# A change to a kernel

A Trainium2 kernel in raw Bass. Each change is traced through the code before it is run; then its result is given, and at the end why.

## The inputs

The reference program's inputs, by name, type and shape:

~~~text
x: float32 [8, 256, 128]
itok_B_0_7: int32 [8]
itok_B_0_3: int32 [8]
L0_cond_wi: float32 [512, 128]
L0_cond_wo: float32 [128, 512]
L0_cond_common_wi_a: float32 [16, 128]
L0_cond_common_wi_b: float32 [512, 16]
L0_cond_common_wo_a: float32 [16, 512]
L0_cond_common_wo_b: float32 [128, 16]
L0_cond_experts_wi_a: float32 [8, 16, 128]
L0_cond_experts_wi_b: float32 [8, 512, 16]
L0_cond_experts_wo_a: float32 [8, 16, 512]
L0_cond_experts_wo_b: float32 [8, 128, 16]
L0_ffn_Wg: float32 [4, 128, 4]
L0_ffn_bg: float32 [4, 4]
L0_ffn_W1: float32 [4, 128, 512]
L0_ffn_b1: float32 [4, 512]
L0_ffn_W2: float32 [4, 512, 128]
L0_ffn_b2: float32 [4, 128]
L1_cond_lora_A: float32 [4, 16, 128]
L1_cond_lora_B: float32 [4, 128, 16]
L1_cond_lang_embed: float32 [4, 128]
L1_ffn_w1_w: float32 [512, 128]
L1_ffn_w1_s: float32 [512]
L1_ffn_w2_w: float32 [512, 128]
L1_ffn_w2_s: float32 [512]
L1_ffn_h1_w: float32 [512, 512]
L1_ffn_h1_s: float32 [512]
L1_ffn_h2_w: float32 [512, 512]
L1_ffn_h2_s: float32 [512]
L1_ffn_w3_w: float32 [128, 512]
L1_ffn_w3_s: float32 [128]
~~~

## The kernel

This version passes the check below.

~~~python
from contextlib import ExitStack
import concourse.bass as bass
from concourse import mybir
ACT = mybir.ActivationFunctionType
ALU = mybir.AluOpType
AX_X = mybir.AxisListType.X
F32 = mybir.dt.float32
F32R = mybir.dt.float32r
I32 = mybir.dt.int32
P = 128
BATCHES, SEQ, D = 8, 256, 128
TOKENS = BATCHES * SEQ
CHUNK = 512
CHUNKS = TOKENS // CHUNK
PER_CHUNK = CHUNK // SEQ
F = 512
FC = F // P
RANK = 16
LORA_EXPERTS, LANGS = 8, 4
COND_ALPHA = 2.0
EXPERTS, ROUNDS = 4, 4
STEPS = CHUNKS * EXPERTS
BLOCKS = CHUNK // P
EARLY = 6
AHEAD = 4
LORA_W = D + F + F + D
MOE_AT = {0: [0], 1: [1], 2: [2], 3: [3], 4: [4], 5: [5], 6: [6, 7]}
FFN_PIECES = 3 + 2 * FC
WARM = 11
RING = 6
MOE_PIECES = 2 * EXPERTS * F // F
V_B1, V_B2, V_S1, V_S2, V_H1, V_H2, V_S3, V_WG = 0, 16, 20, 24, 28, 32, 36, 37
V_N = V_WG + ROUNDS * EXPERTS
MERGES = 2 * BATCHES + 2
Y_COND = BATCHES
Y_MOE = Y_COND + ROUNDS * STEPS
ADD0 = 2
ADD_MOE = ADD0 + ROUNDS * STEPS
LO_MOE = 2 * ROUNDS * STEPS
Z_ALL = 2 * CHUNKS
GATE_OPS = 11
GATED, H1, H2, W3, PROJECT, MIXTURE = range(6)
FFN_UNITS = ([(GATED, 0, 0), (GATED, 0, 1), (MIXTURE, CHUNKS - 1, 0), (GATED, 0, 2), (GATED, 0, 3)]
             + [(GATED, c, f) for c in range(1, CHUNKS - 1) for f in range(FC)]
             + [(H1, 0, 0), (PROJECT, CHUNKS - 1, 0), (H1, 0, 1), (GATED, CHUNKS - 1, 0), (GATED, CHUNKS - 1, 1),
                (H1, 0, 2), (GATED, CHUNKS - 1, 2), (GATED, CHUNKS - 1, 3), (H1, 0, 3)]
             + [(H1, c, o) for c in range(1, CHUNKS) for o in range(FC)]
             + [(H2, 0, o) for o in range(FC)]
             + [u for c in range(1, CHUNKS) for u in [(H2, c, o) for o in range(FC)] + [(W3, c - 1, 0)]]
             + [(W3, CHUNKS - 1, 0)])
FFN_STAGES = ([(GATED, c) for c in range(CHUNKS - 1)] + [(PROJECT, CHUNKS - 1), (GATED, CHUNKS - 1)]
              + [(H1, c) for c in range(CHUNKS)] + [(H2, 0)]
              + [u for c in range(1, CHUNKS) for u in [(H2, c), (W3, c - 1)]] + [(W3, CHUNKS - 1)])
SLOTS = 5
def hidden_at(kind, c):
    return CHUNKS * kind + c
def wide_at(kind, c):
    return CHUNKS * (kind - H1) + c
def adaln_ffn(nc, x_t, batch_ids, cond_base, lora_all, lang_lora, lang_embed,
              moe_w, vecs, gate_bias, ffn_w, out_t):
    ctx = ExitStack()
    with ctx:
        def sb(name, shape, dt):
            return ctx.enter_context(nc.sbuf_tensor(name, shape, dt))
        def sem(name):
            return ctx.enter_context(nc.semaphore(name))
        x0 = sb("x0", [P, CHUNKS, CHUNK], F32)
        cur = sb("cur", [P, CHUNKS, CHUNK], F32)
        xhi = sb("xhi", [P, CHUNKS, CHUNK], F32R)
        xlo = sb("xlo", [P, CHUNKS, CHUNK], F32R)
        moe_hi = sb("moe_hi", [P, 2, EXPERTS * F], F32R)
        moe_lo = sb("moe_lo", [P, 2, EXPERTS * F], F32R)
        ffn_hi = sb("ffn_hi", [P, FFN_PIECES, F], F32R)
        ffn_lo = sb("ffn_lo", [P, FFN_PIECES, F], F32R)
        lang_hi = sb("lang_hi", [P, BATCHES, D], F32R)
        lang_lo = sb("lang_lo", [P, BATCHES, D], F32R)
        hid_hi = sb("hid_hi", [P, 3, FC, CHUNK], F32R)
        hid_lo = sb("hid_lo", [P, 3, FC, CHUNK], F32R)
        act_out = sb("act_out", [P, 2, 2, CHUNK], F32)
        cw_all = sb("cw_all", [P, 2, EXPERTS, CHUNK], F32)
        prod = sb("prod", [P, 2, CHUNK], F32)
        stage = sb("stage", [P, RING * F], F32)
        vec = sb("vec", [P, V_N], F32)
        low_max = sb("low_max", [P, FFN_PIECES], F32)
        low_row = sb("low_row", [P, 1], F32)
        low_any = sb("low_any", [P, 1], F32)
        emb = sb("emb", [P, BATCHES], F32)
        gbias = sb("gbias", [P, ROUNDS * EXPERTS], F32)
        ids = sb("ids", [1, 2 * BATCHES], I32)
        ident = sb("ident", [P, P], F32)
        upper = sb("upper", [P, EXPERTS, EXPERTS], F32)
        need = sb("need", [P, EXPERTS], F32)
        logit = sb("logit", [P, BLOCKS, EXPERTS], F32)
        beats = sb("beats", [P, BLOCKS, EXPERTS, EXPERTS], F32)
        beats_up = sb("beats_up", [P, BLOCKS, EXPERTS, EXPERTS], F32)
        net = sb("net", [P, BLOCKS, EXPERTS, EXPERTS], F32)
        wins = sb("wins", [P, BLOCKS, EXPERTS], F32)
        chosen = sb("chosen", [P, BLOCKS, EXPERTS], F32)
        top = sb("top", [P, BLOCKS], F32)
        below = sb("below", [P, BLOCKS, EXPERTS], F32)
        below_ch = sb("below_ch", [P, BLOCKS, EXPERTS], F32)
        second = sb("second", [P, BLOCKS], F32)
        half_gap = sb("half_gap", [P, BLOCKS, EXPERTS], F32)
        tanh_gap = sb("tanh_gap", [P, BLOCKS, EXPERTS], F32)
        cw_tok = sb("cw_tok", [P, EXPERTS, BLOCKS], F32)
        cw_row = sb("cw_row", [EXPERTS * BLOCKS, P], F32)
        cw_dram = nc.dram_tensor("cw_dram", [2, EXPERTS * CHUNK], F32).ap()
        base = cur[:, CHUNKS - 2:CHUNKS, :]
        lora = stage[:, 0:2 * LORA_W].rearrange("p (h n) -> p h n", h=2)
        lang_f = [at.rearrange("p h (b n) -> p (h b) n", n=2 * D) for at in (act_out[:, 0, :, :], prod[:])]
        merged = act_out[:, 1, :, :]
        mer_hi = ffn_hi[:, 0:2 * AHEAD, :].rearrange("p (b m) f -> p b m f", m=2)
        mer_lo = ffn_lo[:, 0:2 * AHEAD, :].rearrange("p (b m) f -> p b m f", m=2)
        moe_raw = cw_all[:].rearrange("p s e t -> p s (e t)")
        silu = stage[:, 0:FC * CHUNK].rearrange("p (f t) -> p f t", t=CHUNK)
        ffn_raw = stage[:].rearrange("p (i f) -> p i f", f=F)
        bank = ctx.enter_context(nc.psum_tensor("bank", [P, 8, CHUNK], F32))
        MERGE, GATE, LAST = 6, 7, 3
        x_in = [sem(f"x_in{c}") for c in range(CHUNKS)]
        ids_in, base_in, lang_in, small_in = (sem(n) for n in ("ids_in", "base_in", "lang_in", "small_in"))
        lora_in = [sem(f"lora_in{b}") for b in range(BATCHES)]
        moe_in = [sem(f"moe_in{i}") for i in range(4)]
        ffn_in = [sem(f"ffn_in{i}") for i in range(2)]
        const_done = sem("const_done")
        x0_hi, x0_split = sem("x0_hi"), sem("x0_split")
        merge_done = sem("merge_done")
        merge_free = sem("merge_free")
        mer_hi_done, mer_lo_done = sem("mer_hi_done"), sem("mer_lo_done")
        moe_hi_done, moe_lo_done = sem("moe_hi_done"), sem("moe_lo_done")
        cond_h_done = sem("cond_h_done")
        relu_hi, relu_lo = sem("relu_hi"), sem("relu_lo")
        cond_cur, cond_xhi = sem("cond_cur"), sem("cond_xhi")
        h_done = sem("h_done")
        g_done = sem("g_done")
        hi_done, lo_done = sem("hi_done"), sem("lo_done")
        y_done = sem("y_done")
        prod_done = sem("prod_done")
        add_done = sem("add_done")
        res_done = sem("res_done")
        xhi_done, xs_done = sem("xhi_done"), sem("xs_done")
        logit_done, gate_step, tanh_done = sem("logit_done"), sem("gate_step"), sem("tanh_done")
        cw_done, cw_turned, cw_copied, cw_stored = (
            sem(n) for n in ("cw_done", "cw_turned", "cw_copied", "cw_stored"))
        cw_ready = [sem(f"cw_ready{i}") for i in range(2)]
        ffn_hi_done, ffn_lo_done = sem("ffn_hi_done"), sem("ffn_lo_done")
        low_max_done, low_any_done = sem("low_max_done"), sem("low_any_done")
        proj_done, z_hi = sem("proj_done"), sem("z_hi")
        evac_done = sem("evac_done")
        gated_done, silu_done = sem("gated_done"), sem("silu_done")
        unit_done = sem("unit_done")
        o_done, gelu_done = sem("o_done"), sem("gelu_done")
        low_done = [sem(f"low_done{i}") for i in range(2)]
        out_done = sem("out_done")
        block = ctx.enter_context(nc.Block())
        def lora_rows(b):
            return slice(32 * (b % 4), 32 * (b % 4) + 2 * RANK)
        def merge_bank(m):
            return GATE if m < EARLY and m % 2 == 1 else MERGE
        def project_bank(c):
            return LAST if c == CHUNKS - 1 else GATE
        def gated_bank(c, f):
            return (0, 2, 6, 4)[f] if c < CHUNKS - 1 else FC + 2 * (f % 2)
        def out_bank(c):
            return FC - 1 + FC * (c % 2)
        def unsplit(t):
            return cw_all[:, t % 2, :, :] if t < CHUNKS else act_out[:].rearrange("p a b t -> p (a b) t")
        def l1_hidden(parts, mixture, t):
            if t % SLOTS < 3:
                return parts[:, t % SLOTS, :, :]
            return mixture[:, t % SLOTS - 3, :].rearrange("p (i t) -> p i t", t=CHUNK)
        def batch_cols(b):
            return slice(SEQ * (b % PER_CHUNK), SEQ * (b % PER_CHUNK) + SEQ)
        @block.sync
        def _(sp):
            sp.dma_start(ids[:], batch_ids).then_inc(ids_in, 16)
            sp.dma_start(x0[:, 0, :], x_t[:, 0:CHUNK]).then_inc(x_in[0], 16)
            sp.dma_start(base, cond_base).then_inc(base_in, 16)
            sp.wait_ge(ids_in, 16)
            for b in range(BATCHES):
                e = sp.value_load(ids[0:1, b:b + 1], min_val=0, max_val=LORA_EXPERTS - 1)
                sp.dma_start(lora[lora_rows(b), b // 4, :],
                             lora_all[bass.ds(e, 1), :, :].rearrange("e r n -> (e r) n")).then_inc(lora_in[b], 16)
                if b % 2 == 1 and b // 2 + 1 < CHUNKS:
                    c = b // 2 + 1
                    sp.dma_start(x0[:, c, :], x_t[:, c * CHUNK:(c + 1) * CHUNK]).then_inc(x_in[c], 16)
            sp.dma_start(vec[:], vecs).then_inc(small_in, 16)
            sp.dma_start(gbias[:], gate_bias.to_broadcast([P, ROUNDS * EXPERTS])).then_inc(small_in, 16)
            for b in range(BATCHES):
                e = sp.value_load(ids[0:1, BATCHES + b:BATCHES + b + 1], min_val=0, max_val=LANGS - 1)
                sp.dma_start(lang_f[b // 4][0:RANK, b % 4, :],
                             lang_lora[bass.ds(e, 1), :, :].rearrange("e r n -> (e r) n")).then_inc(lang_in, 16)
                sp.dma_start(emb[:, b:b + 1],
                             lang_embed[bass.ds(e, 1), :].rearrange("e d -> d e")).then_inc(lang_in, 16)
            def store_gate(slot, copied, read, stored):
                sp.wait_ge(cw_copied, copied)
                if read is not None:
                    sp.wait_ge(cw_ready[slot], read)
                sp.dma_start(cw_dram[slot:slot + 1, :].rearrange("s (r t) -> (s r) t", t=P), cw_row[:])\
                  .then_inc(cw_stored, 16)
                sp.wait_ge(cw_stored, stored)
            def broadcast_gate(slot):
                sp.dma_start(cw_all[:, slot, :, :].rearrange("p e t -> p (e t)"),
                             cw_dram[slot:slot + 1, :].to_broadcast([P, EXPERTS * CHUNK])).then_inc(cw_ready[slot], 16)
            for slot in range(2):
                store_gate(slot, slot + 1, None, 16 * slot + 16)
            sp.wait_ge(moe_lo_done, MOE_PIECES)
            for slot in range(2):
                broadcast_gate(slot)
            with sp.Fori(1, ROUNDS * CHUNKS // 2) as pair:
                read = sp.to_reg(16 * pair)
                counts = [(sp.to_reg(2 * pair + slot + 1), sp.to_reg(32 * pair + 16 * slot + 16),
                           sp.to_reg(2 * EXPERTS * pair + EXPERTS * (slot - 1) + ADD0)) for slot in range(2)]
                for slot, (copied, stored, gated) in enumerate(counts):
                    store_gate(slot, copied, read, stored)
                    sp.wait_ge(add_done, gated)
                    broadcast_gate(slot)
            for c in range(CHUNKS):
                sp.wait_ge(evac_done, Z_ALL + c + 1)
                sp.dma_start(out_t[:, c * CHUNK:(c + 1) * CHUNK], x0[:, c, :]).then_inc(out_done, 16)
            sp.wait_ge(out_done, 16 * CHUNKS)
        @block.gpsimd
        def _(pool):
            pool.memset(ident[:], 0.0).then_inc(const_done, 1)
            pool.memset(upper[:], 1.0).then_inc(const_done, 1)
            for i in range(EXPERTS):
                pool.memset(need[:, i:i + 1], 2.0 - i).then_inc(const_done, 1)
            pool.wait_ge(const_done, 2 + EXPERTS)
            pool.affine_select(out=ident[:], in_=ident[:], compare_op=ALU.not_equal, fill=1.0, base=0,
                               pattern=[[-1, P]], channel_multiplier=1).then_inc(const_done, 1)
            pool.affine_select(out=upper[:], in_=upper[:], compare_op=ALU.is_gt, fill=0.0, base=0,
                               pattern=[[-1, EXPERTS], [1, EXPERTS]], channel_multiplier=0).then_inc(const_done, 1)
            for b in range(-1, BATCHES):
                for m in range(2 * b + 5 if b >= 0 else 0, min(2 * b + 7, 2 * BATCHES)):
                    pool.wait_ge(mer_hi_done, m + 1)
                    pool.tensor_tensor(mer_lo[:, m // 2 % AHEAD, m % 2, :], merged[:, m % 2, :],
                                       mer_hi[:, m // 2 % AHEAD, m % 2, :].bitcast(F32), ALU.subtract)\
                        .then_inc(mer_lo_done, 1)
                for i in MOE_AT.get(b, ()):
                    piece = slice((i % EXPERTS) * F, (i % EXPERTS + 1) * F)
                    pool.wait_ge(moe_hi_done, i + 1)
                    pool.tensor_tensor(moe_lo[:, i // EXPERTS, piece], moe_raw[:, i // EXPERTS, piece],
                                       moe_hi[:, i // EXPERTS, piece].bitcast(F32), ALU.subtract)\
                        .then_inc(moe_lo_done, 1)
            def residual(c):
                pool.wait_ge(logit_done, CHUNKS * (ROUNDS - 1) + c + 1)
                pool.wait_ge(xs_done, CHUNKS * (ROUNDS - 1) + c + 1)
                pool.tensor_tensor(cur[:, c, :], cur[:, c, :], x0[:, c, :], ALU.add).then_inc(res_done, 1)
            pool.wait_ge(merge_done, MERGES)
            pool.dma_start(ffn_raw, ffn_w[:, 0:RING, :]).then_inc(ffn_in[0], 16)
            for c in range(CHUNKS - 1):
                residual(c)
            for i in range(FFN_PIECES):
                if i == 2:
                    residual(CHUNKS - 1)
                if i == FFN_PIECES - RING:
                    pool.wait_ge(ffn_lo_done, i)
                    pool.dma_start(ffn_raw[:, 0:i, :], ffn_w[:, RING:FFN_PIECES, :]).then_inc(ffn_in[1], 16)
                pool.wait_ge(ffn_hi_done, i + 1)
                pool.tensor_tensor(ffn_lo[:, i, :], ffn_raw[:, i % RING, :], ffn_hi[:, i, :].bitcast(F32),
                                   ALU.subtract).then_inc(ffn_lo_done, 1)
            pool.wait_ge(low_max_done, FFN_PIECES + 1)
            pool.partition_all_reduce(low_any[:], low_row[:], P, bass.bass_isa.ReduceOp.max).then_inc(low_any_done, 1)
            for c in range(CHUNKS):
                t = hidden_at(GATED, c)
                pool.wait_ge(hi_done, LO_MOE + 2 * t + 1)
                pool.tensor_tensor(l1_hidden(hid_lo, moe_lo, t)[:, 0:2, :], unsplit(t)[:, 0:2, :],
                                   l1_hidden(hid_hi, moe_hi, t)[:, 0:2, :].bitcast(F32), ALU.subtract)\
                    .then_inc(low_done[0], 1)
        @block.tensor
        def _(pe):
            def product(out, w_hi, w_lo, r_hi, r_lo, start, stop):
                pe.matmul(out, w_hi, r_hi, start=start, stop=False)
                mm = pe.matmul(out, w_hi, r_lo, start=False, stop=stop and w_lo is None)
                if w_lo is None:
                    return mm
                return pe.matmul(out, w_lo, r_hi, start=False, stop=stop)
            def merge(m):
                if m >= EARLY:
                    pe.wait_ge(merge_free, m)
                elif m >= 2:
                    pe.wait_ge(merge_free, m - 1)
                if m >= 2 * BATCHES:
                    pe.wait_ge(lang_in, 32 * BATCHES)
                    for j in range(4):
                        factors = lang_f[m - 2 * BATCHES][0:RANK, j, :]
                        mm = pe.matmul(bank[:, MERGE, j * D:(j + 1) * D], factors[:, 0:D], factors[:, D:2 * D],
                                       start=True, stop=True)
                    mm.then_inc(merge_done, 1)
                    return
                b, rows, half = m // 2, lora_rows(m // 2), m // 2 // 4
                pe.wait_ge(lora_in[b], 16)
                if m % 2 == 0:
                    pe.matmul(bank[:, merge_bank(m), :], lora[rows, half, 0:D], lora[rows, half, D:D + F],
                              start=True, stop=True).then_inc(merge_done, 1)
                else:
                    for fc in range(FC):
                        a = D + F + fc * P
                        mm = pe.matmul(bank[:, merge_bank(m), fc * D:(fc + 1) * D], lora[rows, half, a:a + P],
                                       lora[rows, half, D + 2 * F:LORA_W], start=True, stop=True)
                    mm.then_inc(merge_done, 1)
            def cond_hidden(b):
                pe.wait_ge(mer_lo_done, 2 * b + 1)
                pe.wait_ge(x0_split, b // PER_CHUNK + 1)
                if b >= 2:
                    pe.wait_ge(relu_lo, b - 1)
                cols = batch_cols(b)
                for f in range(FC):
                    w = slice(f * P, (f + 1) * P)
                    mm = product(bank[:, 2 * (b % 2) + f // 2, (f % 2) * SEQ:(f % 2 + 1) * SEQ],
                                 mer_hi[:, b % AHEAD, 0, w], mer_lo[:, b % AHEAD, 0, w],
                                 xhi[:, b // PER_CHUNK, cols], xlo[:, b // PER_CHUNK, cols], True, True)
                mm.then_inc(cond_h_done, 1)
            def cond_out(b):
                c = b // PER_CHUNK
                pe.wait_ge(mer_lo_done, 2 * b + 2)
                pe.wait_ge(relu_lo, b + 1)
                if c >= 2 and b % PER_CHUNK == 0:
                    pe.wait_ge(xs_done, c - 1)
                for fc in range(FC):
                    w = slice(fc * D, (fc + 1) * D)
                    r = slice((fc % 2) * SEQ, (fc % 2 + 1) * SEQ)
                    mm = product(bank[:, 4 + c % 2, batch_cols(b)], mer_hi[:, b % AHEAD, 1, w], mer_lo[:, b % AHEAD, 1, w],
                                 hid_hi[:, b % 2, fc // 2, r], hid_lo[:, b % 2, fc // 2, r], fc == 0, fc == FC - 1)
                mm.then_inc(y_done, 1)
            def logits(c, rnd):
                for t in range(BLOCKS):
                    mm = pe.matmul(bank[:, GATE, t * EXPERTS:(t + 1) * EXPERTS], cur[:, c, t * P:(t + 1) * P],
                                   vec[:, bass.ds(V_WG + EXPERTS * rnd, EXPERTS)], start=True, stop=True)
                mm.then_inc(logit_done, 1)
            def turn_gate(q):
                pe.wait_ge(cw_done, q + 1)
                pe.transpose(bank[0:EXPERTS * BLOCKS, GATE, P:2 * P], cw_tok[:].rearrange("p e t -> p (e t)"),
                             ident[:]).then_inc(cw_turned, 1)
            def expert_in(n, s, rnd):
                c, e = s // EXPERTS, s % EXPERTS
                if e == 0:
                    pe.wait_ge(xs_done, CHUNKS * rnd + c + 1)
                for f in range(FC):
                    if s != 0 or not isinstance(rnd, int) or rnd:
                        pe.wait_ge(g_done, FC * n + f - 3)
                    w = slice(e * F + f * P, e * F + (f + 1) * P)
                    product(bank[:, f, :], moe_hi[:, 0, w], moe_lo[:, 0, w], xhi[:, c, :], xlo[:, c, :],
                            True, True).then_inc(h_done, 1)
            def expert_out(n, s):
                e = s % EXPERTS
                pe.wait_ge(add_done, n + 1)
                for fc in range(FC):
                    if fc % 2 == 0:
                        pe.wait_ge(lo_done, 2 * n + fc // 2 + 1)
                    w = slice(e * F + fc * D, e * F + (fc + 1) * D)
                    mm = product(bank[:, 4 + s % 2, :], moe_hi[:, 1, w], moe_lo[:, 1, w],
                                 hid_hi[:, s % 2, fc, :], hid_lo[:, s % 2, fc, :], fc == 0, fc == FC - 1)
                mm.then_inc(y_done, 1)
            def project(c):
                pe.wait_ge(xs_done, CHUNKS * ROUNDS + c + 1)
                if c == 0:
                    pe.wait_ge(cw_copied, CHUNKS * ROUNDS)
                    pe.wait_ge(merge_free, MERGES)
                elif c < CHUNKS - 1:
                    pe.wait_ge(evac_done, 2 * c)
                else:
                    pe.wait_ge(unit_done, FC * (c - 1) + LAST // 2 + 1)
                for j in range(PER_CHUNK):
                    b, t = PER_CHUNK * c + j, slice(j * SEQ, (j + 1) * SEQ)
                    mm = product(bank[:, project_bank(c), t], lang_hi[:, b, :], lang_lo[:, b, :], xhi[:, c, t], xlo[:, c, t],
                                 True, True)
                mm.then_inc(proj_done, 1)
            def round_steps(rnd, last):
                for s in range(STEPS):
                    n = STEPS * rnd + s
                    if s < STEPS - 1:
                        expert_in(n + 1, s + 1, rnd)
                    elif not last:
                        expert_in(n + 1, 0, rnd + 1)
                    c = s // EXPERTS - 1
                    if s == 1:
                        pe.wait_ge(add_done, ADD0 + STEPS * rnd)
                        pe.wait_ge(cw_copied, CHUNKS * rnd + CHUNKS - 1)
                        logits(CHUNKS - 1, rnd)
                    elif s % EXPERTS == 1:
                        if last:
                            project(c)
                        else:
                            pe.wait_ge(add_done, ADD0 + n - 1)
                            pe.wait_ge(cw_copied, CHUNKS * (rnd + 1) + c)
                            logits(c, rnd + 1)
                    if last and s == STEPS - 1:
                        return
                    if last and s == STEPS - 2:
                        pe.wait_ge(low_any_done, 1)
                        pe.reg_load(inexact, low_any[0:1, 0:1].bitcast(I32))
                    expert_out(n, s)
                    if s == 3:
                        turn_gate(CHUNKS * rnd + CHUNKS - 1)
                    elif s % EXPERTS == 3 and not last:
                        turn_gate(CHUNKS * (rnd + 1) + c)
            inexact = pe.alloc_register("inexact")
            pe.wait_ge(const_done, 4 + EXPERTS)
            for i in range(WARM):
                pe.matmul(bank[:, GATE, 0:P], ident[:], ident[:], start=True, stop=True)
            for m in range(EARLY - 1):
                merge(m)
            cond_hidden(0)
            merge(EARLY - 1)
            for b in range(BATCHES):
                c = b // 2 - 1
                if b + 1 < BATCHES:
                    cond_hidden(b + 1)
                if b % 2 == 0 and c >= 1:
                    turn_gate(c - 1)
                if 2 * b + 6 < MERGES:
                    merge(2 * b + 6)
                cond_out(b)
                if b % 2 == 0 and c >= 0:
                    if c == 0:
                        pe.wait_ge(small_in, 32)
                    else:
                        pe.wait_ge(cw_copied, c)
                    pe.wait_ge(cond_cur, c + 1)
                    logits(c, 0)
                if 2 * b + 7 < MERGES:
                    merge(2 * b + 7)
            pe.wait_ge(moe_lo_done, MOE_PIECES)
            pe.wait_ge(relu_lo, BATCHES)
            expert_in(0, 0, 0)
            turn_gate(CHUNKS - 2)
            with pe.Fori(0, ROUNDS - 1) as rnd:
                round_steps(rnd, False)
            round_steps(ROUNDS - 1, True)
            def gated(c, f, w_lo):
                at = gated_bank(c, f)
                if c == 0:
                    if f == 0:
                        pe.wait_ge(evac_done, Z_ALL - 2)
                    if f < 2:
                        pe.wait_ge(g_done, FC * (ROUNDS * STEPS - 1) + 2 * f + 2)
                    elif f == 3:
                        pe.wait_ge(prod_done, ROUNDS * STEPS)
                elif c < CHUNKS - 1:
                    pe.wait_ge(unit_done, FC * (c - 1) + f + 1)
                else:
                    if f == 0:
                        pe.wait_ge(evac_done, Z_ALL)
                    pe.wait_ge(unit_done, FC * c if f == 0 else FC * c - 1 if f == 1 else FC * c + f - 1)
                w = slice(f * P, (f + 1) * P)
                product(bank[:, at, :], ffn_hi[:, 0, w], w_lo and ffn_lo[:, 0, w], xhi[:, c, :], xlo[:, c, :], True, True)
                product(bank[:, at + 1, :], ffn_hi[:, 1, w], w_lo and ffn_lo[:, 1, w], xhi[:, c, :], xlo[:, c, :],
                        True, True).then_inc(gated_done, 1)
            def contract(out, piece, w, t, w_lo):
                for i in range(FC):
                    if i % 2 == 0:
                        pe.wait_ge(low_done[i // 2], t + 1)
                    at, cols = piece(i, w)
                    mm = product(out, ffn_hi[:, at, cols], w_lo and ffn_lo[:, at, cols],
                                 l1_hidden(hid_hi, moe_hi, t)[:, i, :], l1_hidden(hid_lo, moe_lo, t)[:, i, :],
                                 i == 0, i == FC - 1)
                return mm
            def wide(kind, c, o, w_lo):
                at = wide_at(kind, c)
                if at == 0:
                    pe.wait_ge(unit_done, FC * (CHUNKS - 2) + o // 2 + 1)
                    if o == LAST:
                        pe.wait_ge(evac_done, Z_ALL)
                elif at == 1:
                    pe.wait_ge(unit_done, FC * (CHUNKS - 1) + 2 + o // 2 + 1)
                else:
                    pe.wait_ge(gelu_done, FC * (at - 2) + o + 1)
                    if o == FC - 1 and kind == H2 and c >= 2:
                        pe.wait_ge(evac_done, Z_ALL + c - 1)
                first = 2 + FC * (kind - H1)
                contract(bank[:, o + FC * (at % 2), :], lambda i, w: (first + i, w), slice(o * P, (o + 1) * P),
                         hidden_at(kind - 1, c), w_lo).then_inc(o_done, 1)
            def narrow(c, w_lo):
                pe.wait_ge(gelu_done, FC * wide_at(H2, c) + FC)
                contract(bank[:, out_bank(c), :], lambda i, w: (FFN_PIECES - 1, slice(i * P, (i + 1) * P)), None,
                         hidden_at(H2, c), w_lo).then_inc(y_done, 1)
            def ffn(w_lo):
                for kind, c, i in FFN_UNITS:
                    if kind == PROJECT:
                        project(c)
                    elif kind == MIXTURE:
                        expert_out(ROUNDS * STEPS - 1, STEPS - 1)
                    elif kind == GATED:
                        gated(c, i, w_lo)
                    elif kind == W3:
                        narrow(c, w_lo)
                    else:
                        wide(kind, c, i, w_lo)
            with pe.If_eq(inexact, 0):
                ffn(None)
            with pe.Else():
                ffn(True)
        @block.scalar
        def _(act):
            def merged_high(m):
                if m >= 2 * BATCHES:
                    act.wait_ge(merge_done, m + 1)
                    half = m - 2 * BATCHES
                    act.activation(lang_hi[:, 4 * half:4 * half + 4, :].rearrange("p b d -> p (b d)"),
                                   bank[:, MERGE, :], ACT.Copy).then_inc(mer_hi_done, 1)
                    return
                b = m // 2
                act.wait_ge(merge_free, m + 1)
                if b >= AHEAD:
                    act.wait_ge(cond_h_done if m % 2 == 0 else y_done, b - AHEAD + 1)
                act.activation(mer_hi[:, b % AHEAD, m % 2, :], merged[:, m % 2, :], ACT.Copy).then_inc(mer_hi_done, 1)
            def tanh_gate(q):
                act.wait_ge(gate_step, GATE_OPS * q + GATE_OPS)
                act.activation(tanh_gap[:], half_gap[:], ACT.Tanh).then_inc(tanh_done, 1)
            def copy_gate(q, first):
                act.wait_ge(cw_turned, q + 1)
                if not first:
                    act.wait_ge(cw_stored, 16 * q)
                act.activation(cw_row[:], bank[0:EXPERTS * BLOCKS, GATE, P:2 * P], ACT.Copy, scale=0.5)\
                   .then_inc(cw_copied, 1)
            def hidden(n, s, first=False):
                e = s % EXPERTS
                for f in range(FC):
                    if f % 2 == 0 and not first:
                        act.wait_ge(lo_done, 2 * n + f // 2 - 1)
                    act.wait_ge(h_done, FC * n + f + 1)
                    act.activation(act_out[:, f // 2, f % 2, :], bank[:, f, :], ACT.Gelu_apprx_tanh,
                                   bias=vec[:, V_B1 + e * FC + f:V_B1 + e * FC + f + 1]).then_inc(g_done, 1)
                    if f % 2 == 1:
                        if f == 1:
                            act.wait_ge(y_done, Y_COND if first else n + Y_COND - 1)
                        act.wait_ge(g_done, FC * n + f + 1)
                        act.activation(hid_hi[:, s % 2, f - 1:f + 1, :], act_out[:, f // 2, :, :], ACT.Copy)\
                           .then_inc(hi_done, 1)
            def project_high(c):
                act.wait_ge(proj_done, c + 1)
                for j in range(PER_CHUNK):
                    b, t = PER_CHUNK * c + j, slice(j * SEQ, (j + 1) * SEQ)
                    act.activation(xhi[:, c, t], bank[:, project_bank(c), t], ACT.Identity, bias=emb[:, b:b + 1])\
                       .then_inc(z_hi, 1)
            def round_steps(rnd, last):
                for s in range(STEPS):
                    n = STEPS * rnd + s
                    if s <= EXPERTS:
                        if s % EXPERTS == 0:
                            copy_gate(CHUNKS * rnd + CHUNKS - 2 + s // EXPERTS, False)
                    elif s % EXPERTS == 0 and not last:
                        copy_gate(CHUNKS * (rnd + 1) + s // EXPERTS - 2, False)
                    if s < STEPS - 1:
                        hidden(n + 1, s + 1)
                    elif not last:
                        hidden(n + 1, 0)
                    c = s // EXPERTS - 1
                    if s == 2:
                        tanh_gate(CHUNKS * rnd + CHUNKS - 1)
                    elif s % EXPERTS == 1 and s > 1 and last:
                        project_high(c)
                    elif s % EXPERTS == 2 and not last:
                        tanh_gate(CHUNKS * (rnd + 1) + c)
                    if last and s < FFN_PIECES:
                        act.wait_ge(ffn_in[s // RING], 16)
                        act.activation(ffn_hi[:, s, :], ffn_raw[:, s % RING, :], ACT.Copy).then_inc(ffn_hi_done, 1)
            def relu_high(b):
                act.wait_ge(cond_h_done, b + 1)
                if b >= 2:
                    act.wait_ge(y_done, b - 1)
                act.activation(hid_hi[:, b % 2, 0:2, :], bank[:, 2 * (b % 2):2 * (b % 2) + 2, :], ACT.Relu)\
                   .then_inc(relu_hi, 1)
            def conditioned(c):
                act.wait_ge(y_done, PER_CHUNK * (c + 1))
                if c >= CHUNKS - 2:
                    act.wait_ge(merge_free, 2 * BATCHES)
                act.activation(cur[:, c, :], bank[:, 4 + c % 2, :], ACT.Copy).then_inc(cond_cur, 1)
                act.activation(xhi[:, c, :], bank[:, 4 + c % 2, :], ACT.Copy).then_inc(cond_xhi, 1)
            act.wait_ge(const_done, 2 + EXPERTS)
            act.activation(low_any[0:1, :], need[0:1, 0:1], ACT.Gelu_apprx_tanh)
            for m in range(EARLY - 1):
                merged_high(m)
            for i in range(4):
                half = slice((i % 2) * 2 * F, (i % 2 + 1) * 2 * F)
                act.dma_start(moe_raw[:, i // 2, half], moe_w[:, i // 2, half]).then_inc(moe_in[i], 16)
            relu_high(0)
            for b in range(BATCHES):
                c = b // 2 - 1
                if b % 2 == 0 and c >= 0:
                    conditioned(c)
                if 2 * b + 5 < MERGES:
                    merged_high(2 * b + 5)
                if b % 2 == 0 and c + 2 < CHUNKS:
                    act.wait_ge(x_in[c + 2], 16)
                    act.activation(xhi[:, c + 2, :], x0[:, c + 2, :], ACT.Copy).then_inc(x0_hi, 1)
                if b + 1 < BATCHES:
                    relu_high(b + 1)
                if b % 2 == 0 and c >= 1:
                    copy_gate(c - 1, c == 1)
                if 2 * b + 6 < MERGES:
                    merged_high(2 * b + 6)
                for i in MOE_AT.get(b, ()):
                    piece = slice((i % EXPERTS) * F, (i % EXPERTS + 1) * F)
                    act.wait_ge(moe_in[i // 2], 16)
                    act.activation(moe_hi[:, i // EXPERTS, piece], moe_raw[:, i // EXPERTS, piece], ACT.Copy)\
                       .then_inc(moe_hi_done, 1)
                if b % 2 == 1 and b >= 3:
                    tanh_gate(c)
            conditioned(CHUNKS - 1)
            act.wait_ge(mer_lo_done, 2 * BATCHES)
            hidden(0, 0, True)
            with act.Fori(0, ROUNDS - 1) as rnd:
                round_steps(rnd, False)
            round_steps(ROUNDS - 1, True)
            def high(t, pr, done, count):
                if pr == 0 and t < 2:
                    act.wait_ge(y_done, Y_MOE - 1 + t)
                act.wait_ge(done, count)
                act.activation(l1_hidden(hid_hi, moe_hi, t)[:, 2 * pr:2 * pr + 2, :], unsplit(t)[:, 2 * pr:2 * pr + 2, :],
                               ACT.Copy)\
                   .then_inc(hi_done, 1)
            for kind, c in FFN_STAGES:
                if kind == PROJECT:
                    project_high(c)
                    high(hidden_at(GATED, c - 1), 1, unit_done, FC * c)
                elif kind == GATED:
                    t = hidden_at(kind, c)
                    if c == 0:
                        act.wait_ge(ffn_lo_done, FFN_PIECES)
                    for f in range(FC):
                        act.wait_ge(gated_done, FC * c + f + 1)
                        if c >= 1:
                            act.wait_ge(unit_done, FC * (c - 1) + f + 1)
                        act.activation(silu[:, f, :], bank[:, gated_bank(c, f), :], ACT.Silu,
                                       scale=vec[:, V_S1 + f:V_S1 + f + 1]).then_inc(silu_done, 1)
                        if f == 1 and 1 <= c < CHUNKS - 1:
                            high(t - 1, 1, unit_done, FC * c)
                        elif f == 2:
                            high(t, 0, unit_done, FC * c + 2)
                    if c == CHUNKS - 1:
                        high(t, 1, unit_done, FC * c + FC)
                elif kind < W3:
                    t, at, v = hidden_at(kind, c), wide_at(kind, c), V_H1 if kind == H1 else V_H2
                    for o in range(FC):
                        act.wait_ge(o_done, FC * at + o + 1)
                        if o % 2 == 0:
                            act.wait_ge(low_done[o // 2], t)
                        act.activation(act_out[:, o // 2, o % 2, :], bank[:, o + FC * (at % 2), :], ACT.Gelu,
                                       scale=vec[:, v + o:v + o + 1]).then_inc(gelu_done, 1)
                        if o % 2 == 1:
                            high(t, o // 2, gelu_done, FC * at + o + 1)
        @block.vector
        def _(dve):
            def x0_low(c):
                dve.wait_ge(x0_hi, c + 1)
                dve.tensor_tensor(xlo[:, c, :], x0[:, c, :], xhi[:, c, :].bitcast(F32), ALU.subtract)\
                   .then_inc(x0_split, 1)
            def merged_sum(m):
                if m >= 2 * BATCHES:
                    half = m - 2 * BATCHES
                    dve.wait_ge(mer_hi_done, m + 1)
                    pick = slice(4 * half, 4 * half + 4)
                    dve.tensor_tensor(lang_lo[:, pick, :].rearrange("p b d -> p (b d)"), bank[:, MERGE, :],
                                      lang_hi[:, pick, :].rearrange("p b d -> p (b d)").bitcast(F32),
                                      ALU.subtract).then_inc(merge_free, 1)
                    return
                b = m // 2
                if m == 0:
                    dve.wait_ge(base_in, 16)
                dve.wait_ge(merge_done, m + 1)
                if m >= 2:
                    dve.wait_ge(mer_lo_done, m - 1)
                dve.scalar_tensor_tensor(merged[:, m % 2, :], bank[:, merge_bank(m), :], COND_ALPHA, base[:, m % 2, :],
                                         ALU.mult, ALU.add).then_inc(merge_free, 1)
            def gate_scores(c, rnd):
                q = CHUNKS * rnd + c
                at = GATE_OPS * q
                shape = [P, BLOCKS, EXPERTS, EXPERTS]
                dve.wait_ge(logit_done, q + 1)
                dve.tensor_tensor(logit[:], bank[:, GATE, 0:BLOCKS * EXPERTS].rearrange("p (t e) -> p t e", e=EXPERTS),
                                  gbias[:, bass.ds(EXPERTS * rnd, EXPERTS)].unsqueeze(1)
                                  .to_broadcast([P, BLOCKS, EXPERTS]), ALU.add).then_inc(gate_step, 1)
                dve.wait_ge(gate_step, at + 1)
                dve.tensor_tensor(beats[:], logit[:].unsqueeze(3).to_broadcast(shape),
                                  logit[:].unsqueeze(2).to_broadcast(shape), ALU.is_ge).then_inc(gate_step, 1)
                dve.tensor_reduce(top[:], logit[:], AX_X, ALU.max).then_inc(gate_step, 1)
                dve.wait_ge(gate_step, at + 2)
                dve.tensor_tensor(beats_up[:].rearrange("p t i j -> p t (i j)"),
                                  beats[:].rearrange("p t i j -> p t (i j)"),
                                  upper[:].rearrange("p i j -> p (i j)").unsqueeze(1)
                                  .to_broadcast([P, BLOCKS, EXPERTS * EXPERTS]), ALU.mult).then_inc(gate_step, 1)
                dve.wait_ge(gate_step, at + 3)
                dve.tensor_tensor(below[:], logit[:], top[:].unsqueeze(2).to_broadcast([P, BLOCKS, EXPERTS]),
                                  ALU.subtract).then_inc(gate_step, 1)
                dve.wait_ge(gate_step, at + 4)
                dve.tensor_tensor(net[:], beats_up[:], beats_up[:].rearrange("p t i j -> p t j i"),
                                  ALU.subtract).then_inc(gate_step, 1)
                dve.wait_ge(gate_step, at + 6)
                dve.tensor_reduce(wins[:], net[:], AX_X, ALU.add).then_inc(gate_step, 1)
                dve.wait_ge(gate_step, at + 7)
                dve.tensor_tensor(chosen[:], wins[:], need[:].unsqueeze(1).to_broadcast([P, BLOCKS, EXPERTS]),
                                  ALU.is_ge).then_inc(gate_step, 1)
                dve.wait_ge(gate_step, at + 8)
                dve.tensor_tensor(below_ch[:], below[:], chosen[:], ALU.mult).then_inc(gate_step, 1)
                dve.wait_ge(gate_step, at + 9)
                dve.tensor_reduce(second[:], below_ch[:], AX_X, ALU.add).then_inc(gate_step, 1)
                dve.wait_ge(gate_step, at + 10)
                dve.scalar_tensor_tensor(half_gap[:], second[:].unsqueeze(2).to_broadcast([P, BLOCKS, EXPERTS]),
                                         -0.5, below[:], ALU.mult, ALU.add).then_inc(gate_step, 1)
            def gate_weights(q):
                dve.wait_ge(tanh_done, q + 1)
                dve.scalar_tensor_tensor(cw_tok[:].rearrange("p e t -> p t e"), tanh_gap[:], 1.0, chosen[:],
                                         ALU.add, ALU.mult).then_inc(cw_done, 1)
            def hidden_low(n, s):
                for pr in range(2):
                    dve.wait_ge(hi_done, 2 * n + pr + 1)
                    dve.tensor_tensor(hid_lo[:, s % 2, 2 * pr:2 * pr + 2, :], act_out[:, pr, :, :],
                                      hid_hi[:, s % 2, 2 * pr:2 * pr + 2, :].bitcast(F32), ALU.subtract)\
                       .then_inc(lo_done, 1)
            def mixture_sum(rnd, s, last):
                n, c, e = STEPS * rnd + s, s // EXPERTS, s % EXPERTS
                if e == 0:
                    dve.wait_ge(cw_ready[c % 2], 16 * (2 * rnd + c // 2 + 1))
                dve.wait_ge(y_done, Y_COND + n + 1)
                dve.wait_ge(add_done, n + 1)
                dve.scalar_tensor_tensor(prod[:, s % 2, :], bank[:, 4 + s % 2, :], vec[:, V_B2 + e:V_B2 + e + 1],
                                         cw_all[:, c % 2, e, :], ALU.add, ALU.mult).then_inc(prod_done, 1)
                dve.wait_ge(prod_done, n + 1)
                dve.wait_ge(add_done, ADD0 + n)
                if last and e == 0:
                    dve.wait_ge(res_done, c + 1)
                dve.tensor_tensor(cur[:, c, :], cur[:, c, :], prod[:, s % 2, :], ALU.add).then_inc(add_done, 1)
            def round_steps(rnd, last):
                for s in range(STEPS):
                    n, c, e = STEPS * rnd + s, s // EXPERTS, s % EXPERTS
                    if s == 3:
                        gate_weights(CHUNKS * rnd + CHUNKS - 1)
                    elif s % EXPERTS == 3 and not last:
                        gate_weights(CHUNKS * (rnd + 1) + c - 1)
                    if s < STEPS - 1:
                        hidden_low(n + 1, s + 1)
                    elif not last:
                        hidden_low(n + 1, 0)
                    if last and e == 1 and c >= 1:
                        project_low(c - 1)
                    if last and s == STEPS - 1:
                        return
                    mixture_sum(rnd, s, last)
                    if s == 1:
                        gate_scores(CHUNKS - 1, rnd)
                    elif s % EXPERTS == 1 and not last:
                        gate_scores(c - 1, rnd + 1)
                    if last and 1 <= s <= FFN_PIECES:
                        dve.wait_ge(ffn_lo_done, s)
                        dve.tensor_reduce(low_max[:, s - 1:s], ffn_lo[:, s - 1, :].bitcast(F32), AX_X, ALU.max,
                                          apply_absolute_value=True).then_inc(low_max_done, 1)
                    elif last and s == FFN_PIECES + 1:
                        dve.wait_ge(low_max_done, FFN_PIECES)
                        dve.tensor_reduce(low_row[:], low_max[:], AX_X, ALU.max).then_inc(low_max_done, 1)
                    if e == EXPERTS - 1:
                        split_cur(rnd, c)
            def split_cur(rnd, c):
                dve.wait_ge(add_done, ADD0 + STEPS * rnd + EXPERTS * c + EXPERTS)
                dve.tensor_copy(xhi[:, c, :], cur[:, c, :]).then_inc(xhi_done, 1)
                dve.wait_ge(xhi_done, CHUNKS * rnd + c + 1)
                dve.tensor_tensor(xlo[:, c, :], cur[:, c, :], xhi[:, c, :].bitcast(F32), ALU.subtract)\
                   .then_inc(xs_done, 1)
            def project_low(c):
                dve.wait_ge(z_hi, PER_CHUNK * c + PER_CHUNK)
                for j in range(PER_CHUNK):
                    b, t = PER_CHUNK * c + j, slice(j * SEQ, (j + 1) * SEQ)
                    dve.scalar_tensor_tensor(xlo[:, c, t], bank[:, project_bank(c), t], emb[:, b:b + 1],
                                             xhi[:, c, t].bitcast(F32), ALU.add, ALU.subtract).then_inc(evac_done, 1)
            def conditioned_low(c):
                dve.wait_ge(cond_cur, c + 1)
                dve.wait_ge(cond_xhi, c + 1)
                dve.tensor_tensor(xlo[:, c, :], bank[:, 4 + c % 2, :], xhi[:, c, :].bitcast(F32), ALU.subtract)\
                   .then_inc(xs_done, 1)
            def relu_low(b):
                dve.wait_ge(relu_hi, b + 1)
                dve.scalar_tensor_tensor(hid_lo[:, b % 2, 0:2, :], bank[:, 2 * (b % 2):2 * (b % 2) + 2, :], 0.0,
                                         hid_hi[:, b % 2, 0:2, :].bitcast(F32), ALU.max, ALU.subtract)\
                   .then_inc(relu_lo, 1)
            dve.wait_ge(x_in[0], 16)
            dve.tensor_copy(xhi[:, 0, :], x0[:, 0, :]).then_inc(x0_hi, 1)
            x0_low(0)
            for m in range(EARLY):
                merged_sum(m)
            relu_low(0)
            for b in range(BATCHES):
                c = b // 2 - 1
                if EARLY <= 2 * b + 5 < MERGES:
                    merged_sum(2 * b + 5)
                if b % 2 == 1 and c >= 0:
                    if c == 0:
                        dve.wait_ge(small_in, 32)
                        dve.wait_ge(const_done, 4 + EXPERTS)
                    gate_scores(c, 0)
                if 2 * b + 6 < MERGES:
                    merged_sum(2 * b + 6)
                if b + 1 < BATCHES:
                    relu_low(b + 1)
                if b % 2 == 1 and c >= 0:
                    gate_weights(c)
                if b % 2 == 0:
                    if c >= 0:
                        conditioned_low(c)
                    if c + 2 < CHUNKS:
                        x0_low(c + 2)
            conditioned_low(CHUNKS - 1)
            dve.wait_ge(xs_done, CHUNKS)
            for i in range(2):
                dve.memset(prod[:, i, :], 0.0).then_inc(add_done, 1)
            hidden_low(0, 0)
            with dve.Fori(0, ROUNDS - 1) as rnd:
                round_steps(rnd, False)
            round_steps(ROUNDS - 1, True)
            def stage_low(t, pr):
                dve.wait_ge(hi_done, LO_MOE + 2 * t + pr + 1)
                dve.tensor_tensor(l1_hidden(hid_lo, moe_lo, t)[:, 2 * pr:2 * pr + 2, :], unsplit(t)[:, 2 * pr:2 * pr + 2, :],
                                  l1_hidden(hid_hi, moe_hi, t)[:, 2 * pr:2 * pr + 2, :].bitcast(F32), ALU.subtract)\
                   .then_inc(low_done[pr], 1)
            for kind, c in FFN_STAGES:
                if kind == PROJECT:
                    project_low(c)
                    stage_low(hidden_at(GATED, c - 1), 1)
                elif kind == W3:
                    dve.wait_ge(y_done, Y_MOE + c + 1)
                    dve.scalar_tensor_tensor(x0[:, c, :], bank[:, out_bank(c), :], vec[:, V_S3:V_S3 + 1], cur[:, c, :],
                                             ALU.mult, ALU.add).then_inc(evac_done, 1)
                else:
                    t = hidden_at(kind, c)
                    if kind == GATED:
                        for f in range(FC):
                            if f == 2 and 1 <= c < CHUNKS - 1:
                                stage_low(t - 1, 1)
                            dve.wait_ge(silu_done, FC * c + f + 1)
                            if c >= 2 and f % 2 == 0:
                                dve.wait_ge(low_done[f // 2], t - 1)
                            dve.scalar_tensor_tensor(unsplit(t)[:, f, :], bank[:, gated_bank(c, f) + 1, :],
                                                     vec[:, V_S2 + f:V_S2 + f + 1], silu[:, f, :],
                                                     ALU.mult, ALU.mult).then_inc(unit_done, 1)
                            if c == 0 and f == 1:
                                mixture_sum(ROUNDS - 1, STEPS - 1, True)
                        if c == 0:
                            split_cur(ROUNDS - 1, CHUNKS - 1)
                        if c == CHUNKS - 1:
                            stage_low(t, 1)
                    else:
                        for pr in range(2):
                            stage_low(t, pr)
def kernel(**inputs):
    import numpy as np
    import concourse.bacc as bacc
    from concourse.bass_utils import run_bass_kernel_spmd
    a = {k: np.asarray(v) for k, v in inputs.items()}
    def down(w):
        return w.T.reshape(-1, P, w.shape[0]).transpose(1, 0, 2)
    def cols(v):
        return v.reshape(-1, P).T
    def factors(ia, ib, oa, ob):
        return np.concatenate([ia, np.swapaxes(ib, -1, -2), oa, np.swapaxes(ob, -1, -2)], axis=-1)
    c, f, g = "L0_cond_", "L0_ffn_", "L1_ffn_"
    common, expert = (factors(*(a[f"{c}{kind}_{w}"] for w in ("wi_a", "wi_b", "wo_a", "wo_b")))
                      for kind in ("common", "experts"))
    arrays = {
        "x_t": a["x"].reshape(TOKENS, D).T,
        "batch_ids": np.concatenate([a["itok_B_0_7"], a["itok_B_0_3"]]).reshape(1, 2 * BATCHES),
        "cond_base": np.stack([a[c + "wi"].T, down(a[c + "wo"]).reshape(P, F)], axis=1),
        "lora_all": np.concatenate([np.broadcast_to(common, expert.shape), expert], axis=1),
        "lang_lora": np.concatenate([a["L1_cond_lora_A"], np.swapaxes(a["L1_cond_lora_B"], 1, 2)], axis=2),
        "lang_embed": a["L1_cond_lang_embed"],
        "moe_w": np.stack([a[f + "W1"].transpose(1, 0, 2).reshape(P, EXPERTS * F),
                           a[f + "W2"].reshape(EXPERTS * FC, P, D).transpose(1, 0, 2).reshape(P, EXPERTS * F)], axis=1),
        "vecs": np.concatenate([cols(a[f + "b1"]), cols(a[f + "b2"]), cols(a[g + "w1_s"]), cols(a[g + "w2_s"]),
                                cols(a[g + "h1_s"]), cols(a[g + "h2_s"]), cols(a[g + "w3_s"]),
                                a[f + "Wg"].transpose(1, 0, 2).reshape(P, ROUNDS * EXPERTS)], axis=1),
        "gate_bias": a[f + "bg"].reshape(1, ROUNDS * EXPERTS),
        "ffn_w": np.concatenate([a[g + "w1_w"].T[:, None, :], a[g + "w2_w"].T[:, None, :], down(a[g + "h1_w"]),
                                 down(a[g + "h2_w"]), down(a[g + "w3_w"]).reshape(P, 1, F)], axis=1),
    }
    arrays = {k: np.ascontiguousarray(v) for k, v in arrays.items()}
    nc = bacc.Bacc("TRN2", target_bir_lowering=False, num_devices=1)
    args = [nc.dram_tensor(k, v.shape, mybir.dt.from_np(v.dtype), kind="ExternalInput").ap()
            for k, v in arrays.items()]
    out = nc.dram_tensor("out_t", (P, TOKENS), F32, kind="ExternalOutput").ap()
    adaln_ffn(nc, *args, out)
    r = run_bass_kernel_spmd(nc, [arrays], core_ids=[0])
    return np.ascontiguousarray(r.results[0]["out_t"].T).reshape(BATCHES, SEQ, D)
~~~

## The check

Each version is built for the chip and then run in the instruction-level simulator with its race detector on. The run must end, and the outputs must be finite and agree with the reference within bounds. A version can fail by a data race, a semaphore race, a deadlock, NaN or inf, wrong values, a read of memory that it has not written, or a refusal by the build. The simulator fills memory that was never written with NaN and refuses most reads of bytes that still belong to an earlier tile.

## Change 1, to the kernel above

~~~diff
--- before.py
+++ after.py
@@ -811,6 +811,8 @@
                 dve.tensor_tensor(l1_hidden(hid_lo, moe_lo, t)[:, 2 * pr:2 * pr + 2, :], unsplit(t)[:, 2 * pr:2 * pr + 2, :],
                                   l1_hidden(hid_hi, moe_hi, t)[:, 2 * pr:2 * pr + 2, :].bitcast(F32), ALU.subtract)\
                    .then_inc(low_done[pr], 1)
+            dve.wait_ge(logit_done, 16)
+            dve.transpose(act_out[0:32, 0, 0, :], bank[0:32, 6, :]).then_inc(x0_hi, 1)
             for kind, c in FFN_STAGES:
                 if kind == PROJECT:
                     project_low(c)
~~~

### Trace

1. The diff has one hunk, in the vector block after `stage_low` and before the `FFN_STAGES` loop.
 - `dve.wait_ge(logit_done, 16)`: a new wait.
 - `dve.transpose(act_out[0:32, 0, 0, :], bank[0:32, 6, :]).then_inc(x0_hi, 1)`: reads PSUM bank 6, partitions 0-31, 512 fp32; writes SBUF `act_out` slot (0,0), partitions 0-31; raises `x0_hi`.

2. Can the wait hang? `logits` raises `logit_done` once per call. Chunks 0-2 of round 0 come in the conditioning loop. `round_steps` adds chunk 3 at s=1 and, unless last, chunks 0-2 of the next round at s=5, 9, 13. That gives 3 + 3*4 + 1 = 16. The 16th comes from s=1 of the last round, and DVE already waited for q=15 in `gate_scores(CHUNKS - 1, 3)`. The wait is met at once and orders nothing later than that.

3. Is `x0_hi` disturbed? Its waits are `dve.wait_ge(x0_hi, c + 1)`, c=0..3, all on DVE in the conditioning section. The normal total is 4 (one from DVE, three from ACT), and the new increment makes 5 after the last wait. Closed: no later wait reads it.

4. Are the operands legal and written? VectorE may read PSUM and write SBUF, and the Trainium skill's VectorE page gives its transpose as 32x32 blocks. [32, 512] fp32 is sixteen such blocks, both operands starting at partition 0. The skill states no dtype limit for this form. Bank 6 was filled across 512 columns by merges 16 and 17 (`j * D` for j=0..3, D=128). DVE's wait `mer_hi_done, m + 1` in `merged_sum` follows ACT's read, which follows `merge_done`. The bytes exist.

5. Does the `act_out` write hit live data? The last mixture use is n=63: ACT writes it with Gelu, ACT reads it into `hid_hi`, and DVE reads it in `hidden_low(63, 15)`. That function waits `hi_done` up to 2*63+2 = 128, so ACT's reads have finished; DVE's own read is covered by the wait `prod_done >= 63` in `mixture_sum` for n=62, which comes between the read and the transpose. Next writers: `unsplit(t)` is `act_out` only for t>=4, thus H1, where ACT first waits `o_done` and `low_done[0] >= 4`. The fourth Pool increment needs `hi_done` from ACT's `high`, itself after `unit_done` from DVE instructions behind the transpose in its queue. No early overwrite is found here.

6. Who next writes bank 6? `gated_bank(c, f)` is `(0, 2, 6, 4)[f]`, so `gated(0, 2)` writes banks 6 and 7. Does PE wait for the transpose before that? The order in `FFN_UNITS` is GATED 0,0; GATED 0,1; MIXTURE; GATED 0,2.
 - `gated(0, 0)`: `evac_done >= 6`, met by `project_low` 0, 1, 2 at DVE steps s=5, 9, 13; `g_done >= 4*63+2 = 254`, from ACT.
 - `gated(0, 1)`: `g_done >= 256`, from ACT.
 - `expert_out(63, 15)`: `add_done >= 64`, which is two memsets plus mixtures 0..61; `lo_done >= 127`, then 128, from `hidden_low(63, 15)`.
 - `gated(0, 2)`: for c == 0 the branches cover f == 0, f < 2 and f == 3. With f=2 there is no wait.

7. DVE's order near this point: at s=14, `hidden_low(63, 15)` raises `lo_done` to 128, then `mixture_sum` for n=62 runs. At s=15 it returns. Then come the new wait and the transpose. The latest DVE event that PE has demanded is `lo_done` 128, ahead of the transpose. Could a different gate cover it? `low_any_done` traces back to `low_max` reductions at s<=12, also earlier. `prod_done >= 64` is waited only by f==3, after the bank 6 write. `unit_done` is first needed by PE after these units.

8. Conversely, does DVE wait for the PE write? The transpose waits only `logit_done`; `y_done >= 71` in the preceding mixture concerns `expert_out(62)`. So neither order holds. PE may issue `gated(0, 2)` into bank 6 while DVE reads quadrant 0 of it. Both the `If_eq` and `Else` bodies run the same unit list, so the branch does not matter. The PSUM page warns that a TensorE write and a VectorE read on one bank and quadrant are not arbitrated and collide. In time PE has roughly two dozen matmuls first, so overlap may be missed, but the missing order is structural.

9. Bank 7 and the other banks are untouched by the transpose, and `act_out[0:32, 0, 0, :]` holds no value wanted afterwards. Wrong output values do not follow directly: the transposed data is overwritten by H1's Gelu before any read.

10. Weighing: the wait, `x0_hi` and `act_out` close. The open fault is bank 6, read by DVE and written by `gated(0, 2)` on PE with no semaphore path between them. The forecast is a data race reported by the race detector. A build refusal of the transpose is a smaller possibility.

Verdict before the run: it fails with a data race (chance of passing: 5 in 100).

### Result

The version failed with a data race.

~~~text
PsumBankConflict: PSUM bank conflict (core 0): DVE READ(bank) and the earlier PE WRITE(bank) both use PSUM bank 6, partitions 0-31, and nothing orders them: the earlier instruction is PE instruction #1895 and engine DVE is only synchronized with PE instructions through #1873.
Prior Instruction I-2217 :  PE Matmult out=[dt.float32@bank_set+3072:[[4096, 128], [1, 512]]] in=[dt.float32r@xlo_set:[[2048, 128], [1, 512]], dt.float32r@ffn_hi_set+256:[[5632, 128], [1, 128]]] start_tensor_calc=False stop_tensor_calc=True tile_size=(128, 128) tile_position=(0, 0) 
Current Instruction I-5469 : DVE StreamTranspose wait:S[logit_done]>=16 out=[dt.float32@act_out_set:[[2048, 32], [1, 512]]] in=[dt.float32@bank_set+3072:[[4096, 32], [1, 512]]]  update:S[x0_hi]++1
~~~

## Trying a fix

Steps 6 to 8 found this fault. Offset 3072 is 6 * 512, bank 6; `ffn_hi_set+256` is `gated(0, 2)`'s w1 slice. PE #1895 lies past #1873, the last one ordered before DVE. PE needs a wait for the transpose's fifth `x0_hi` increment there.

~~~diff
--- before.py
+++ after.py
@@ -435,4 +435,6 @@
                     if f < 2:
                         pe.wait_ge(g_done, FC * (ROUNDS * STEPS - 1) + 2 * f + 2)
+                    elif f == 2:
+                        pe.wait_ge(x0_hi, CHUNKS + 1)
                     elif f == 3:
                         pe.wait_ge(prod_done, ROUNDS * STEPS)
~~~

`x0_hi` totals five: two from DVE, three from ACT. A PE wait for 5 therefore counts the transpose and puts the bank 6 write after its read, in both branch bodies. The transpose's own wait is only `logit_done` 16, and that count and the waits ahead of it on DVE, such as `hi_done` 128 and `y_done >= 71`, are met by work ahead of `gated(0, 2)`, so no cycle forms. DVE's own waits stop at 4, and the fifth increment follows them. The remaining risk is a hidden conflict over `act_out`, which step 5 closes. Chance of passing: 93 in 100.

The patched version passed the check.

The run confirms that the one added wait closes the reported conflict and that no second fault shows in the simulator; the patched version was not run on a chip. The patch cures the fault and keeps the whole change. It gives up any overlap of `gated(0, 2)` with the transpose. The same wait before the `MIXTURE` call of `expert_out` would also serve, but would hold PE earlier than needed.

## Why change 1 failed

The deciding rule, in the message and on the Trainium skill's PSUM page: two engines on one bank and quadrant need an order. Before the change DVE's last read of bank 6 was the second language merge in `merged_sum`, and `project(0)` waits `merge_free` for it. That protected `gated(0, 2)`, which had no wait of its own.

On a chip, actual overlap would raise `PSUM_COLLISION` by the PSUM page; not run.

The trace in hindsight. The forecast was right. Step 6 decided it by finding that `gated(0, 2)` has no wait of its own; steps 7 and 8 completed both directions, and all three hold. The doubt about overlap in time is settled for the checker: it objects to the missing order. The doubt about a build refusal of the transpose is settled too, since `StreamTranspose` was built and reached with these operands. The patched version passed with the `act_out` write and the extra `x0_hi` increment in place, which agrees with steps 3 and 5.

To carry over. When an added instruction reads a PSUM bank in the middle of a kernel, list the nearest accesses of the other engines to the same bank and quadrants, before it and after it, reads included. Check for a semaphore path from each earlier access to the new read and from the new read to each later one, looking for loop cases such as f == 2 that wait on nothing.
